# The final 256-to-1 layer moved from two accumulating matmuls to VectorE weighting and a ones-vector matmul

A Trainium2 kernel in raw Bass, reviewed for correctness before it was run.

## The reference

~~~python
import numpy as np
import jax
import jax.numpy as jnp
def _softmax(x, axis=-1):
    return jax.nn.softmax(x, axis=axis)
def _gelu(x):
    return jax.nn.gelu(x, approximate=True)
def _silu(x):
    return jax.nn.silu(x)
def _sigmoid(x):
    return jax.nn.sigmoid(x)
def _layernorm(x, axis=-1, eps=1e-05):
    m = jnp.mean(x, axis=axis, keepdims=True)
    v = jnp.var(x, axis=axis, keepdims=True)
    return (x - m) / jnp.sqrt(v + eps)
def _scatter_add(tgt, idx, src, axis=0):
    return tgt.at[idx].add(src)
def _segment_sum(src, seg, n):
    return jax.ops.segment_sum(src, seg, n)
kernel_name = 'mk_dlrm_tower_d1_rec_r8_a82cc0'
def setup_inputs(seed: int=0):
    np.random.seed(seed)
    _w = jnp.asarray
    def _rec_inputs():
        import jax
        import jax.numpy as jnp
        _tk = jax.random.key(seed)
        ids = jnp.stack([jax.random.randint(jax.random.fold_in(_tk, 200 + f), (2048,), 0, v, jnp.int32) for f, v in enumerate([1000, 1000, 12500, 1250, 125000, 1250, 1250, 1000, 12500, 1000, 12500, 1000, 12500, 1000, 1000, 12500, 1000, 12500, 1000, 1000, 12500, 1250, 12500, 1000, 1000, 1000])], axis=1)
        tbl_0 = 0.05 * jax.random.normal(jax.random.fold_in(_tk, 500 + 0), (1000, 128), jnp.float32)
        tbl_1 = 0.05 * jax.random.normal(jax.random.fold_in(_tk, 500 + 1), (1000, 128), jnp.float32)
        tbl_2 = 0.05 * jax.random.normal(jax.random.fold_in(_tk, 500 + 2), (12500, 128), jnp.float32)
        tbl_3 = 0.05 * jax.random.normal(jax.random.fold_in(_tk, 500 + 3), (1250, 128), jnp.float32)
        tbl_4 = 0.05 * jax.random.normal(jax.random.fold_in(_tk, 500 + 4), (125000, 128), jnp.float32)
        tbl_5 = 0.05 * jax.random.normal(jax.random.fold_in(_tk, 500 + 5), (1250, 128), jnp.float32)
        tbl_6 = 0.05 * jax.random.normal(jax.random.fold_in(_tk, 500 + 6), (1250, 128), jnp.float32)
        tbl_7 = 0.05 * jax.random.normal(jax.random.fold_in(_tk, 500 + 7), (1000, 128), jnp.float32)
        tbl_8 = 0.05 * jax.random.normal(jax.random.fold_in(_tk, 500 + 8), (12500, 128), jnp.float32)
        tbl_9 = 0.05 * jax.random.normal(jax.random.fold_in(_tk, 500 + 9), (1000, 128), jnp.float32)
        tbl_10 = 0.05 * jax.random.normal(jax.random.fold_in(_tk, 500 + 10), (12500, 128), jnp.float32)
        tbl_11 = 0.05 * jax.random.normal(jax.random.fold_in(_tk, 500 + 11), (1000, 128), jnp.float32)
        tbl_12 = 0.05 * jax.random.normal(jax.random.fold_in(_tk, 500 + 12), (12500, 128), jnp.float32)
        tbl_13 = 0.05 * jax.random.normal(jax.random.fold_in(_tk, 500 + 13), (1000, 128), jnp.float32)
        tbl_14 = 0.05 * jax.random.normal(jax.random.fold_in(_tk, 500 + 14), (1000, 128), jnp.float32)
        tbl_15 = 0.05 * jax.random.normal(jax.random.fold_in(_tk, 500 + 15), (12500, 128), jnp.float32)
        tbl_16 = 0.05 * jax.random.normal(jax.random.fold_in(_tk, 500 + 16), (1000, 128), jnp.float32)
        tbl_17 = 0.05 * jax.random.normal(jax.random.fold_in(_tk, 500 + 17), (12500, 128), jnp.float32)
        tbl_18 = 0.05 * jax.random.normal(jax.random.fold_in(_tk, 500 + 18), (1000, 128), jnp.float32)
        tbl_19 = 0.05 * jax.random.normal(jax.random.fold_in(_tk, 500 + 19), (1000, 128), jnp.float32)
        tbl_20 = 0.05 * jax.random.normal(jax.random.fold_in(_tk, 500 + 20), (12500, 128), jnp.float32)
        tbl_21 = 0.05 * jax.random.normal(jax.random.fold_in(_tk, 500 + 21), (1250, 128), jnp.float32)
        tbl_22 = 0.05 * jax.random.normal(jax.random.fold_in(_tk, 500 + 22), (12500, 128), jnp.float32)
        tbl_23 = 0.05 * jax.random.normal(jax.random.fold_in(_tk, 500 + 23), (1000, 128), jnp.float32)
        tbl_24 = 0.05 * jax.random.normal(jax.random.fold_in(_tk, 500 + 24), (1000, 128), jnp.float32)
        tbl_25 = 0.05 * jax.random.normal(jax.random.fold_in(_tk, 500 + 25), (1000, 128), jnp.float32)
        _rk = jax.random.fold_in(_tk, 7)
        r_dense_features = -0.000520686 + 1.00062 * jax.random.normal(jax.random.fold_in(_rk, 101), (2048, 128), jnp.float32)
        W_top1 = 0.0405887 * jax.random.normal(jax.random.fold_in(_tk, 801), (607, 512), jnp.float32)
        W_top2 = 0.0441942 * jax.random.normal(jax.random.fold_in(_tk, 802), (512, 256), jnp.float32)
        W_top3 = 0.0625 * jax.random.normal(jax.random.fold_in(_tk, 803), (256, 1), jnp.float32)
        b_top1 = jnp.zeros((512,), jnp.float32)
        b_top2 = jnp.zeros((256,), jnp.float32)
        return (r_dense_features, ids, tbl_0, tbl_1, tbl_2, tbl_3, tbl_4, tbl_5, tbl_6, tbl_7, tbl_8, tbl_9, tbl_10, tbl_11, tbl_12, tbl_13, tbl_14, tbl_15, tbl_16, tbl_17, tbl_18, tbl_19, tbl_20, tbl_21, tbl_22, tbl_23, tbl_24, tbl_25, W_top1, b_top1, W_top2, b_top2, W_top3)
    r_dense_features, ids, tbl_0, tbl_1, tbl_2, tbl_3, tbl_4, tbl_5, tbl_6, tbl_7, tbl_8, tbl_9, tbl_10, tbl_11, tbl_12, tbl_13, tbl_14, tbl_15, tbl_16, tbl_17, tbl_18, tbl_19, tbl_20, tbl_21, tbl_22, tbl_23, tbl_24, tbl_25, W_top1, b_top1, W_top2, b_top2, W_top3 = _rec_inputs()
    def _L0_rec_setup():
        import jax, jax.numpy as jnp
        import numpy as np
        B, F, D = (2048, 26, 128)
        key = jax.random.key(seed)
        k1, k2 = jax.random.split(key)
        dense_features = jax.random.normal(k1, (B, D), dtype=jnp.float32)
        sparse_values = jax.random.normal(k2, (B, F, D), dtype=jnp.float32)
        return {'dense_features': dense_features, 'sparse_values': sparse_values}
    _L0_rec_all = _L0_rec_setup()
    _L0_rec_in = {k: v for k, v in _L0_rec_all.items() if k in ()}
    del _L0_rec_all
    return {'r_dense_features': r_dense_features, 'ids': ids, 'tbl_0': tbl_0, 'tbl_1': tbl_1, 'tbl_2': tbl_2, 'tbl_3': tbl_3, 'tbl_4': tbl_4, 'tbl_5': tbl_5, 'tbl_6': tbl_6, 'tbl_7': tbl_7, 'tbl_8': tbl_8, 'tbl_9': tbl_9, 'tbl_10': tbl_10, 'tbl_11': tbl_11, 'tbl_12': tbl_12, 'tbl_13': tbl_13, 'tbl_14': tbl_14, 'tbl_15': tbl_15, 'tbl_16': tbl_16, 'tbl_17': tbl_17, 'tbl_18': tbl_18, 'tbl_19': tbl_19, 'tbl_20': tbl_20, 'tbl_21': tbl_21, 'tbl_22': tbl_22, 'tbl_23': tbl_23, 'tbl_24': tbl_24, 'tbl_25': tbl_25, 'W_top1': W_top1, 'b_top1': b_top1, 'W_top2': W_top2, 'b_top2': b_top2, 'W_top3': W_top3}
def reference(r_dense_features, ids, tbl_0, tbl_1, tbl_2, tbl_3, tbl_4, tbl_5, tbl_6, tbl_7, tbl_8, tbl_9, tbl_10, tbl_11, tbl_12, tbl_13, tbl_14, tbl_15, tbl_16, tbl_17, tbl_18, tbl_19, tbl_20, tbl_21, tbl_22, tbl_23, tbl_24, tbl_25, W_top1, b_top1, W_top2, b_top2, W_top3):
    import jax
    import jax.numpy as jnp
    def _L0_rec_ref(dense_features, sparse_values):
        import jax, jax.numpy as jnp
        import numpy as np
        B, F, D = (2048, 26, 128)
        sd = jnp.einsum('bfd,bd->bf', sparse_values, dense_features)
        ss = jnp.einsum('bfd,bgd->bfg', sparse_values, sparse_values)
        iu, ju = jnp.triu_indices(F, k=1)
        pairs = ss[:, iu, ju]
        return jnp.concatenate([dense_features, sd, pairs], axis=1)
    e = jnp.stack([tbl_0[ids[:, 0]], tbl_1[ids[:, 1]], tbl_2[ids[:, 2]], tbl_3[ids[:, 3]], tbl_4[ids[:, 4]], tbl_5[ids[:, 5]], tbl_6[ids[:, 6]], tbl_7[ids[:, 7]], tbl_8[ids[:, 8]], tbl_9[ids[:, 9]], tbl_10[ids[:, 10]], tbl_11[ids[:, 11]], tbl_12[ids[:, 12]], tbl_13[ids[:, 13]], tbl_14[ids[:, 14]], tbl_15[ids[:, 15]], tbl_16[ids[:, 16]], tbl_17[ids[:, 17]], tbl_18[ids[:, 18]], tbl_19[ids[:, 19]], tbl_20[ids[:, 20]], tbl_21[ids[:, 21]], tbl_22[ids[:, 22]], tbl_23[ids[:, 23]], tbl_24[ids[:, 24]], tbl_25[ids[:, 25]]], axis=1)
    z = _L0_rec_ref(r_dense_features, e)
    z = z.reshape(z.shape[0], -1)
    h = jnp.concatenate([z, r_dense_features], axis=1)
    h = jnp.maximum(h @ W_top1 + b_top1, 0.0)
    h = jnp.maximum(h @ W_top2 + b_top2, 0.0)
    y = h @ W_top3
    return y
_drawn_inputs = setup_inputs
def setup_inputs(seed=0):
    import zlib
    import numpy as np
    out = dict(_drawn_inputs(seed))
    spreads = {'b_top1': (0.0, 0.1), 'b_top2': (0.0, 0.1)}
    factors = {}
    for name, (base, spread) in spreads.items():
        noise = np.random.default_rng([zlib.crc32(name.encode()), seed]).standard_normal(out[name].shape)
        drawn = base * np.exp(spread * noise) if base else spread * noise
        out[name] = jnp.asarray(drawn.astype(out[name].dtype))
    for name, factor in factors.items():
        out[name] = (out[name] * factor).astype(out[name].dtype)
    return out
~~~

## The kernel before

This version passed the check below.

~~~python
from contextlib import ExitStack
import concourse.bass as bass
from concourse import mybir
F32 = mybir.dt.float32
F32R = mybir.dt.float32r
I32 = mybir.dt.int32
U32 = mybir.dt.uint32
ALU = mybir.AluOpType
ACT = mybir.ActivationFunctionType
P = 128
BATCH = 2048
D = 128
NF = 26
GROUP = 256
NGROUP = BATCH // GROUP
TILES = GROUP // P
NJ, NP = 4, 64
NQ = NP // TILES
SLOTS = NF + 1
ROWS = NJ * SLOTS - 1
VOCAB = [1000, 1000, 12500, 1250, 125000, 1250, 1250, 1000, 12500, 1000, 12500, 1000, 12500,
         1000, 1000, 12500, 1000, 12500, 1000, 1000, 12500, 1250, 12500, 1000, 1000, 1000]
NX = 7
SMALL = 1000
VC = 8
VP = SMALL // VC
PICKED = [f for f in range(NF) if VOCAB[f] == SMALL][:NX]
GATHERED = [f for f in range(NF) if f not in PICKED]
NG = len(GATHERED)
ORDER = GATHERED + PICKED
MAIN = [range(0, 12, 2), range(1, 12, 2)]
REST = [range(12, NF, 2), range(13, NF, 2)]
def runs(slots):
    return sum(NF - s for s in slots)
NMAIN, NREST = [runs(m) for m in MAIN], [runs(r) for r in REST]
CHUNK = [NMAIN[0], NMAIN[1], NP + NREST[1]]
ZCOLS = NMAIN[0] + CHUNK[2]
REST_ROWS = [(0, NP), (NP, CHUNK[2])]
OFF = [runs(MAIN[s % 2][:s // 2]) if s in MAIN[s % 2] else
       NMAIN[0] + NP * (s % 2) + runs(range(REST[s % 2][0], s, 2)) for s in range(NF)]
H1, H2 = 512, 256
M1, M2 = H1 // P, H2 // P
RING = 3
STAGE = 3
HALF = (NX + 1) // 2
TRUNS = [(s, min(4, NG + 1 - s)) for s in range(0, NG + 1, 4)]
TUNITS = [(t, s, n) for t in range(TILES) for s, n in TRUNS]
GUNITS = NP // 4
GTUNITS = [list(range(s, min(s + 8, NF), 2)) for s in range(0, NF, 8)]
PICK_UNITS = [list(range(k, min(k + 2, NX))) for k in range(0, NX, 2)]
FILL = {"G": [0], "L1X": [], "GT": [1, 2], "ZT": [3, 4], "L1": [5], "L2": [6]}
NT = len(TRUNS)
T_FILL = {"L1": range(NT // 2), "L2": range(NT // 2, NT)}
PROLOGUE_T = [range(0), range(0), range(0, 2), range(2, 3), range(3, 4), range(4, NT), range(0)]
LATE = 5
MIDDLE = 2
E0, E1, G0, G1, T0, T1, H0, H1B = range(8)
BANK = {("PICK", u): (E0, E1)[u % 2] for u in range(len(PICK_UNITS))}
BANK |= {("T", u): (T0, T1, G0, G1)[u % 4] for u in range(NT)}
BANK |= {("G", u): (T0, T1, G0, G1)[u % 4] for u in range(GUNITS)}
BANK |= {("T", u): (E0, E1, H0, H1B)[(u - NT) % 4] for u in range(NT, 2 * NT)}
BANK |= {("GT", u): (T0, T1, G0, G1)[u % 4] for u in range(len(GTUNITS))}
BANK |= {("ZT", 0): T0, ("ZT", 1): T1, ("L1", 0): H0, ("L1", 1): H1B, ("L2", 0): H0, ("L2", 1): H1B, ("L3", 0): H0}
USES = list(BANK)
AHEAD = (GUNITS // TILES - 2, GUNITS // TILES - 2)
BEFORE = {use: sum(BANK[o] == BANK[use] for o in USES[:n]) for n, use in enumerate(USES)}
PER_GROUP = [sum(BANK[o] == b for o in USES) for b in range(8)]
FULL_BEFORE = {use: sum(BANK[o] == BANK[use] and o[0] != "PICK" for o in USES[:n]) for n, use in enumerate(USES)}
FULL_PER_GROUP = [sum(BANK[o] == b and o[0] != "PICK" for o in USES) for b in range(8)]
def gram_steps(units):
    steps = []
    for u in units:
        steps += [(v, j) for v, j in ((u, 3), (u - 1, 1), (u, 2), (u - 1, 0)) if v in units]
    return steps + [(units[-1], 1), (units[-1], 0)]
GRAM_STEPS = [gram_steps(range(n)) + gram_steps(range(n, GUNITS)) for n in AHEAD]
def build(nc, dense, idx, rows, gathered_tables, picked_tables, w1p, w1a, w1b, b1, w2, b2, w3,
          ident_in, vid_in, y):
    with ExitStack() as ctx:
        def sb(name, shape, dt=F32):
            return ctx.enter_context(nc.sbuf_tensor(name, shape, dt))
        def sem(name):
            return ctx.enter_context(nc.semaphore(name))
        idx_sb = [sb(f"idx{h}", [P, TILES, NG], U32) for h in (0, 1)]
        dense_sb = [sb(f"dense{h}", [P, TILES, D]) for h in (0, 1)]
        rows_sb = [sb(f"rows{q}", [P, HALF, GROUP], I32) for q in (0, 1)]
        E = sb("E", [P, 2 * TILES, NG, D])
        ET = sb("ET", [P, NP, NJ, SLOTS])
        shared = sb("shared", [P, max(STAGE * VC * D, NF * NP + NJ * ZCOLS)])
        raw = shared[:, 0:STAGE * VC * D].rearrange("p (n m) -> p n m", n=STAGE)
        G = shared[0:ROWS, 0:NF * NP].rearrange("q (f p) -> q f p", p=NP)
        Z = shared[:, NF * NP:NF * NP + NJ * ZCOLS].rearrange("p (j m) -> p j m", j=NJ)
        y_row = sb("y_row", [1, 2, GROUP])
        table_hi = sb("table_hi", [P, NX, VC * D], F32R)
        table_lo = sb("table_lo", [P, NX, VC * D], F32R)
        onehot = sb("onehot", [P, RING, VC, GROUP], F32R)
        zT_hi = sb("zT_hi", [P, len(CHUNK), GROUP], F32R)
        zT_lo = sb("zT_lo", [P, len(CHUNK), GROUP], F32R)
        xT_hi = sb("xT_hi", [P, GROUP], F32R)
        xT_lo = sb("xT_lo", [P, GROUP], F32R)
        h1T = sb("h1T", [P, M1, GROUP])
        h2T = sb("h2T", [P, M2, GROUP])
        ident = sb("ident", [P, P])
        vid = sb("vid", [P, VC])
        w1p_hi = sb("w1p_hi", [P, len(CHUNK), H1], F32R)
        w1p_lo = sb("w1p_lo", [P, len(CHUNK), H1], F32R)
        w1d_hi = sb("w1d_hi", [P, H1], F32R)
        w1d_lo = sb("w1d_lo", [P, H1], F32R)
        w1_raw = E[:, 2 * TILES - 1, :, :].rearrange("p a b -> p (a b)")
        w1p_raw = w1_raw[:, 0:len(CHUNK) * H1].rearrange("p (c m) -> p c m", c=len(CHUNK))
        w1a_raw = w1_raw[:, 3 * H1:4 * H1]
        w1b_raw = h1T[:, 0:2, :].rearrange("p a b -> p (a b)")
        w2_sb = sb("w2_sb", [P, M1, H2])
        w3_sb = sb("w3_sb", [P, M2])
        b1_sb = sb("b1_sb", [P, M1])
        b2_sb = sb("b2_sb", [P, M2])
        bank = [ctx.enter_context(nc.psum_tensor(f"bank_{n}", [P, 512], F32))
                for n in ("E0", "E1", "G0", "G1", "T0", "T1", "H0", "H1")]
        consts_loaded = sem("consts_loaded")
        weights_loaded = sem("weights_loaded")
        w1_loaded = sem("w1_loaded")
        idx_loaded = [sem(f"idx_loaded{h}") for h in (0, 1)]
        dense_loaded = [sem(f"dense_loaded{h}") for h in (0, 1)]
        rows_loaded = [sem(f"rows_loaded{q}") for q in (0, 1)]
        raw_loaded = [sem(f"raw_loaded{n}") for n in range(STAGE)]
        gathered = [[sem(f"gathered{n}_{k}") for k in range(len(TRUNS))] for n in range(2 * TILES)]
        hi_ready = sem("hi_ready")
        lo_ready = sem("lo_ready")
        w1d_sum = sem("w1d_sum")
        w1_hi_ready = sem("w1_hi_ready")
        w1_ready = sem("w1_ready")
        z_hi_ready = sem("z_hi_ready")
        x_lo_ready = sem("x_lo_ready")
        onehot_ready = sem("onehot_ready")
        onehot_used = sem("onehot_used")
        bank_full = [sem(f"bank_full{b}") for b in range(8)]
        bank_empty = [sem(f"bank_empty{b}") for b in range(8)]
        pe_turns = sem("pe_turns")
        pool_turns = sem("pool_turns")
        block_copied = sem("block_copied")
        y_stored = [sem(f"y_stored{h}") for h in (0, 1)]
        block = ctx.enter_context(nc.Block())
        def wait_empty(eng, use, i, h):
            b = BANK[use]
            eng.wait_ge(bank_empty[b], i * (2 * PER_GROUP[b]) + (h * PER_GROUP[b] + BEFORE[use] + 1))
        def wait_copied(eng, uses, i, h):
            for use in {BANK[u]: u for u in uses}.values():
                b = BANK[use]
                eng.wait_ge(bank_empty[b], i * (2 * PER_GROUP[b]) + (h * PER_GROUP[b] + BEFORE[use] + 2))
        def wait_full(eng, use, i, h):
            b = BANK[use]
            n = FULL_PER_GROUP[b]
            eng.wait_ge(bank_full[b], i * (2 * n) + (h * n + FULL_BEFORE[use] + 1))
        def picked(i, h, k):
            return i * (2 * NX) + (h * NX + k + 1)
        def blocks_until(h, step):
            return sum(j > 0 for _, j in GRAM_STEPS[h][:GRAM_STEPS[h].index(step) + 1])
        def zt_main():
            return bank[BANK["ZT", 0]][0:NMAIN[0], :].rearrange("m (j a p) -> m a j p", j=NJ, a=2)
        def zt_rest(a):
            r0, r1 = REST_ROWS[a]
            return bank[BANK["ZT", 1]][r0:r1, :].rearrange("m (j a p) -> m a j p", j=NJ, a=2)[:, a, :, :]
        def group_no(i, h):
            return i * 2 + h
        def et_slots(tile, s, n):
            return ET[:, NQ * tile:NQ * (tile + 1), :, s:s + n].rearrange("d q j f -> d f j q")
        @block.sync
        def _(sync):
            def load_gather_inputs(i, h):
                g = group_no(i, h)
                sync.dma_start(idx_sb[h][:, :, :],
                               idx[bass.ds(g * TILES, TILES), :, :].rearrange("t p f -> p t f")
                               ).then_inc(idx_loaded[h], 16)
                sync.dma_start(dense_sb[h][:, :, :],
                               dense[bass.ds(g * TILES, TILES), :, :].rearrange("t p d -> p t d")
                               ).then_inc(dense_loaded[h], 16)
            def load_rows(i, h, first=False):
                for q in (0, 1):
                    tables = range(q * HALF, min((q + 1) * HALF, NX))
                    if not first:
                        sync.wait_ge(onehot_ready, picked(i, h - 1, tables[-1]))
                    src = rows[:, tables[0]:tables[-1] + 1, bass.ds(group_no(i, h) * GROUP, GROUP)]
                    sync.dma_start(rows_sb[q][:, 0:len(tables), :], src.to_broadcast([P, len(tables), GROUP])
                                   ).then_inc(rows_loaded[q], 16)
            def load_raw(n):
                if n >= STAGE:
                    sync.wait_ge(lo_ready, n - STAGE + 1)
                src = picked_tables[n].rearrange("(p c) d -> p (c d)", c=VC)
                for a, b in ((0, 112), (112, VP)):
                    sync.dma_start(raw[a:b, n % STAGE, :], src[a:b, :]).then_inc(raw_loaded[n % STAGE], 16)
            load_gather_inputs(0, 0)
            load_raw(0)
            load_rows(0, 0, first=True)
            load_raw(1)
            load_raw(2)
            load_gather_inputs(0, 1)
            for n in range(3, NX):
                load_raw(n)
            load_rows(0, 1)
            with sync.Fori(1, NGROUP // 2) as i:
                for h in (0, 1):
                    wait_full(sync, ("T", len(TUNITS) - 1), i - 1, h)
                    load_gather_inputs(i, h)
                    load_rows(i, h)
            for h in (0, 1):
                sync.wait_ge(y_stored[h], NGROUP // 2 * 16 + 1)
        @block.gpsimd
        def _(pool):
            with pool.Fori(0, NGROUP // 2) as i:
                for h in (0, 1):
                    pool.wait_ge(idx_loaded[h], i * 16 + 16)
                    pool.sem_inc(pool_turns, 1)
                    for t in range(TILES):
                        if (h, t) == (1, TILES - 1):
                            pool.wait_ge(w1_ready, 1)
                        for run, (s, n) in enumerate(TRUNS):
                            for table in range(max(s, 1) - 1, s + n - 1):
                                pool.indirect_dma_start(
                                    out=E[:, h * TILES + t, table, :], out_offset=None,
                                    in_=gathered_tables[table],
                                    in_offset=bass.IndirectOffsetOnAxis(ap=idx_sb[h][:, t, table:table + 1], axis=0),
                                ).then_inc(gathered[h * TILES + t][run], 16)
        @block.tensor
        def _(pe):
            def pick(k, i, h, first=False):
                use = ("PICK", k // 2)
                pe.wait_ge(onehot_ready, picked(i, h, k))
                if k % 2 == 0 and not first:
                    wait_empty(pe, use, i, h)
                for c in range(VC):
                    for part in (table_hi, table_lo):
                        last = nc.tensor.matmul(
                            bank[BANK[use]][:, (k % 2) * GROUP:(k % 2 + 1) * GROUP],
                            part[0:VP, k, c * D:(c + 1) * D], onehot[0:VP, k % RING, c, :],
                            start=(c == 0 and part is table_hi), stop=(c == VC - 1 and part is table_lo))
                last.then_inc(onehot_used, 1)
            def fill(stage, i, h, more):
                if more:
                    for k in FILL[stage]:
                        pick(k, i, h + 1)
                    transpose_rows(T_FILL.get(stage, ()), i, h + 1)
            def transpose_rows(units, i, h):
                i, h = (i + 1, 0) if h == 2 else (i, h)
                for u in units:
                    t, s, n = TUNITS[u]
                    if s == 0:
                        pe.wait_ge(dense_loaded[h], i * 16 + 16)
                    tables = n - (s == 0)
                    pe.wait_ge(gathered[h * TILES + t][s // 4], i * (16 * tables) + 16 * tables)
                    wait_empty(pe, ("T", u), i, h)
                    b = BANK["T", u]
                    for k in range(n):
                        src = dense_sb[h][:, t, :] if s + k == 0 else E[:, h * TILES + t, s + k - 1, :]
                        last = nc.tensor.transpose(bank[b][:, k * P:(k + 1) * P], src, ident[:, :])
                    last.then_inc(bank_full[b], 1)
            def gram(units, i, h):
                for u in units:
                    t, first = divmod(u, GUNITS // TILES)
                    if u == 0:
                        wait_copied(pe, [("PICK", n) for n in range(len(PICK_UNITS))], i, h)
                    if first == 0:
                        wait_copied(pe, [("T", n) for n, unit in enumerate(TUNITS) if unit[0] == t], i, h)
                    b = BANK["G", u]
                    wait_empty(pe, ("G", u), i, h)
                    for k in range(4):
                        p = 4 * u + k
                        last = nc.tensor.matmul(
                            bank[b][0:ROWS, k * NJ * NF:(k + 1) * NJ * NF].rearrange("m (j f) -> m j f", j=NJ),
                            ET[:, p, :, :].rearrange("d j s -> d (j s)")[:, 1:], ET[:, p, :, 0:NF],
                            start=True, stop=True)
                    last.then_inc(bank_full[b], 1)
            def l1_out(m):
                return bank[BANK["L1", m // 2]][:, (m % 2) * GROUP:(m % 2 + 1) * GROUP]
            def group(i, h, more=True):
                gram(range(AHEAD[h]), i, h)
                transpose_rows(range(NT, 2 * NT), i, h)
                gram(range(AHEAD[h], GUNITS), i, h)
                fill("G", i, h, more)
                pe.wait_ge(weights_loaded, 16 * 4)
                pe.wait_ge(w1_ready, 1)
                pe.wait_ge(x_lo_ready, i * 2 + (h + 1))
                for u in (0, 1):
                    wait_empty(pe, ("L1", u), i, h)
                    for m in (2 * u, 2 * u + 1):
                        for n, (w, x) in enumerate(((w1d_hi, xT_hi), (w1d_hi, xT_lo), (w1d_lo, xT_hi))):
                            nc.tensor.matmul(l1_out(m), w[:, m * P:(m + 1) * P], x[:, :],
                                             start=(m % 2 == 0 and n == 0), stop=False)
                fill("L1X", i, h, more)
                wait_copied(pe, [("G", u) for u in range(GUNITS)], i, h)
                for u, slots in enumerate(GTUNITS):
                    b = BANK["GT", u]
                    wait_empty(pe, ("GT", u), i, h)
                    pe.sem_inc(pe_turns, 1)
                    for k, s in enumerate(slots):
                        last = nc.tensor.transpose(bank[b][:, k * NJ * SLOTS:k * NJ * SLOTS + ROWS],
                                                   G[:, s:s + 2, :].rearrange("q f p -> q (f p)"),
                                                   ident[0:ROWS, 0:ROWS])
                    last.then_inc(bank_full[b], 1)
                fill("GT", i, h, more)
                wait_copied(pe, [("GT", u) for u in range(len(GTUNITS))], i, h)
                pe.sem_inc(pe_turns, 1)
                for u, (c0, n) in enumerate(((0, NMAIN[0]), (NMAIN[0], CHUNK[2]))):
                    b = BANK["ZT", u]
                    for j in range(NJ):
                        last = nc.tensor.transpose(bank[b][0:n, j * P:(j + 1) * P], Z[:, j, c0:c0 + n], ident[:, :])
                    last.then_inc(bank_full[b], 1)
                fill("ZT", i, h, more)
                pe.wait_ge(z_hi_ready, i * 4 + (2 * h + 1))
                for m in range(M1):
                    cols = slice(m * P, (m + 1) * P)
                    for c, n in enumerate(CHUNK):
                        if (m, c) == (0, 2):
                            pe.wait_ge(z_hi_ready, i * 4 + (2 * h + 2))
                        for w in (w1p_hi, w1p_lo):
                            nc.tensor.matmul(l1_out(m), w[0:n, c, cols], zT_hi[0:n, c, :], start=False, stop=False)
                    if m == 0:
                        wait_copied(pe, [("ZT", 0), ("ZT", 1)], i, h)
                    for c, n in enumerate(CHUNK):
                        last = nc.tensor.matmul(l1_out(m), w1p_hi[0:n, c, cols], zT_lo[0:n, c, :], start=False,
                                                stop=(m % 2 == 1 and c == len(CHUNK) - 1))
                    if m % 2:
                        last.then_inc(bank_full[BANK["L1", m // 2]], 1)
                fill("L1", i, h, more)
                for u in range(M2):
                    b = BANK["L2", u]
                    for c in range(M1):
                        if u == 0 and c % 2 == 0:
                            wait_copied(pe, [("L1", c // 2)], i, h)
                        last = nc.tensor.matmul(bank[b][:, 0:GROUP], w2_sb[:, c, u * P:(u + 1) * P], h1T[:, c, :],
                                                start=(c == 0), stop=(c == M1 - 1))
                    last.then_inc(bank_full[b], 1)
                fill("L2", i, h, more)
                b = BANK["L3", 0]
                for c in range(M2):
                    wait_copied(pe, [("L2", c)], i, h)
                    last = nc.tensor.matmul(bank[b][0:1, 0:GROUP], w3_sb[:, c:c + 1], h2T[:, c, :],
                                            start=(c == 0), stop=(c == M2 - 1))
                last.then_inc(bank_full[b], 1)
            for k in range(NX):
                pe.wait_ge(lo_ready, k + 1)
                pick(k, 0, 0, first=(k // 2 < 2))
                if k == 0:
                    pe.wait_ge(consts_loaded, 16 * 2)
                transpose_rows(PROLOGUE_T[k], 0, 0)
            with pe.Fori(0, NGROUP // 2 - 1) as i:
                group(i, 0)
                group(i, 1)
            group(NGROUP // 2 - 1, 0)
            group(NGROUP // 2 - 1, 1, more=False)
        @block.scalar
        def _(act):
            def copy_rows(units, i, h):
                i, h = (i + 1, 0) if h == 2 else (i, h)
                for u in units:
                    if TUNITS[u][1] // 4 % 2:
                        continue
                    t, s, n = TUNITS[u]
                    b = BANK["T", u]
                    wait_full(act, ("T", u), i, h)
                    if s == 0:
                        nc.scalar.activation(xT_hi[:, :].rearrange("d (j t q) -> d j t q", j=NJ, t=TILES)[:, :, t, :],
                                             bank[b][:, 0:P].rearrange("d (j q) -> d j q", j=NJ), ACT.Copy)
                    nc.scalar.activation(et_slots(t, s, n),
                                         bank[b][:, 0:n * P].rearrange("d (f j q) -> d f j q", f=n, j=NJ),
                                         ACT.Copy).then_inc(bank_empty[b], 1)
            def copy_picked(unit, i, h):
                ks = PICK_UNITS[unit]
                b = BANK["PICK", unit]
                act.wait_ge(onehot_used, picked(i, h, ks[-1]))
                s, n = NG + 1 + ks[0], len(ks)
                nc.scalar.activation(ET[:, :, :, s:s + n].rearrange("d p j f -> d f j p"),
                                     bank[b][:, 0:n * GROUP].rearrange("d (f j p) -> d f j p", f=n, j=NJ),
                                     ACT.Copy).then_inc(bank_empty[b], 1)
            def fill(stage, i, h, more):
                if more:
                    for unit, ks in enumerate(PICK_UNITS):
                        if ks[-1] in FILL[stage]:
                            copy_picked(unit, i, h + 1)
                    copy_rows(T_FILL.get(stage, ()), i, h + 1)
            def copy_gram(units, i, h):
                for u, j in gram_steps(units):
                    b = BANK["G", u]
                    rows = SLOTS * j + NF
                    src = bank[b][0:rows, 0:4 * NJ * NF].rearrange("m (k j f) -> m k j f", k=4, j=NJ)
                    if j == NJ - 1:
                        wait_full(act, ("G", u), i, h)
                    else:
                        act.wait_ge(block_copied, i * (2 * (NJ - 1) * GUNITS)
                                    + (h * (NJ - 1) * GUNITS + blocks_until(h, (u, j + 1))))
                    nc.scalar.activation(G[0:rows, :, 4 * u:4 * u + 4].rearrange("m f k -> m k f"), src[:, :, j, :],
                                         ACT.Copy).then_inc(block_copied if j else bank_empty[b], 1)
            def group(i, h, more=True):
                copy_gram(range(AHEAD[h]), i, h)
                copy_rows(range(NT, 2 * NT), i, h)
                copy_gram(range(AHEAD[h], GUNITS), i, h)
                fill("G", i, h, more)
                fill("L1X", i, h, more)
                for u, slots in enumerate(GTUNITS):
                    b = BANK["GT", u]
                    wait_full(act, ("GT", u), i, h)
                    for k, s in enumerate(slots):
                        for a in (0, 1):
                            src = bank[b][NP * a:NP * (a + 1), k * NJ * SLOTS:(k + 1) * NJ * SLOTS].rearrange(
                                "p (j f) -> p j f", j=NJ)
                            last = nc.scalar.activation(
                                Z[NP * a:NP * (a + 1), :, OFF[s + a]:OFF[s + a] + NF - s - a],
                                src[:, :, s + a:NF], ACT.Copy)
                    last.then_inc(bank_empty[b], 1)
                fill("GT", i, h, more)
                wait_full(act, ("ZT", 0), i, h)
                n = NMAIN[0]
                nc.scalar.activation(zT_hi[0:n, 0:2, :].rearrange("m a (j p) -> m a j p", j=NJ),
                                     zt_main(), ACT.Copy).then_inc(z_hi_ready, 1)
                wait_full(act, ("ZT", 1), i, h)
                for a, (r0, r1) in enumerate(REST_ROWS):
                    last = nc.scalar.activation(zT_hi[r0:r1, 2, :].rearrange("m (j p) -> m j p", j=NJ),
                                                zt_rest(a), ACT.Copy)
                last.then_inc(z_hi_ready, 1)
                fill("ZT", i, h, more)
                b = BANK["L1", 0]
                wait_full(act, ("L1", 0), i, h)
                for m in (0, 1):
                    last = nc.scalar.activation(h1T[:, m, :], bank[b][:, m * GROUP:(m + 1) * GROUP], ACT.Relu,
                                                bias=b1_sb[:, m:m + 1])
                last.then_inc(bank_empty[b], 1)
                fill("L1", i, h, more)
                b = BANK["L2", 0]
                wait_full(act, ("L2", 0), i, h)
                nc.scalar.activation(h2T[:, 0, :], bank[b][:, 0:GROUP], ACT.Relu,
                                     bias=b2_sb[:, 0:1]).then_inc(bank_empty[b], 1)
                fill("L2", i, h, more)
                b = BANK["L3", 0]
                wait_full(act, ("L3", 0), i, h)
                act.wait_ge(y_stored[h], i * 16 + 1)
                nc.scalar.activation(y_row[:, h, :].rearrange("a (t j q) -> a j t q", t=TILES, j=NJ),
                                     bank[b][0:1, 0:GROUP].rearrange("a (j t q) -> a j t q", j=NJ, t=TILES),
                                     ACT.Copy).then_inc(bank_empty[b], 1)
                wait_copied(act, [("L3", 0)], i, h)
                act.dma_start(y[bass.ds(group_no(i, h) * GROUP, GROUP)].rearrange("(a s) -> a s", a=1),
                              y_row[:, h, :]).then_inc(y_stored[h], 16)
            act.dma_start(vid[:, :], vid_in).then_inc(consts_loaded, 16)
            act.dma_start(ident[:, :], ident_in).then_inc(consts_loaded, 16)
            for b in range(8):
                act.sem_inc(bank_empty[b], 1)
            for h in (0, 1):
                act.sem_inc(y_stored[h], 1)
            act.dma_start(b1_sb[:, :], b1).then_inc(weights_loaded, 16)
            act.dma_start(b2_sb[:, :], b2).then_inc(weights_loaded, 16)
            act.dma_start(w3_sb[:, :], w3).then_inc(weights_loaded, 16)
            for n in range(NX):
                act.wait_ge(raw_loaded[n % STAGE], 32 * (n // STAGE + 1))
                nc.scalar.activation(table_hi[0:VP, n, :], raw[0:VP, n % STAGE, :], ACT.Copy).then_inc(hi_ready, 1)
                if n == 1:
                    act.dma_start(w1p_raw[:, :, :], w1p.rearrange("(c p) m -> p c m", p=P)).then_inc(w1_loaded, 16)
                    act.dma_start(w1a_raw, w1a).then_inc(w1_loaded, 16)
                    act.dma_start(w1b_raw, w1b).then_inc(w1_loaded, 16)
                    act.dma_start(w2_sb[:, :, :], w2.rearrange("(c p) m -> p c m", p=P)).then_inc(weights_loaded, 16)
                if n == NX - 2:
                    act.wait_ge(w1_loaded, 16 * 3)
                    nc.scalar.activation(w1p_hi[:, :, :], w1p_raw[:, :, :], ACT.Copy).then_inc(w1_hi_ready, 1)
                for unit, ks in enumerate(PICK_UNITS):
                    if ks[-1] == n - 1:
                        copy_picked(unit, 0, 0)
                if n > 0:
                    copy_rows(PROLOGUE_T[n - 1], 0, 0)
            copy_picked(len(PICK_UNITS) - 1, 0, 0)
            copy_rows(PROLOGUE_T[NX - 1], 0, 0)
            act.wait_ge(w1d_sum, 1)
            nc.scalar.activation(w1d_hi[:, :], w1a_raw, ACT.Copy).then_inc(w1_hi_ready, 1)
            with act.Fori(0, NGROUP // 2 - 1) as i:
                group(i, 0)
                group(i, 1)
            group(NGROUP // 2 - 1, 0)
            group(NGROUP // 2 - 1, 1, more=False)
        @block.vector
        def _(dve):
            def make_onehot(k, i, h, first=False):
                q = k // HALF
                if k % HALF == 0:
                    dve.wait_ge(rows_loaded[q], i * 32 + 16 * (h + 1))
                if k >= RING:
                    dve.wait_ge(onehot_used, picked(i, h, k - RING))
                elif not first:
                    dve.wait_ge(onehot_used, picked(i, h - 1, k + RING if k + RING < NX else k))
                for c in range(VC):
                    last = nc.vector.tensor_scalar(onehot[0:VP, k % RING, c, :], rows_sb[q][0:VP, k % HALF, :],
                                                   vid[0:VP, c:c + 1], None, op0=ALU.is_equal)
                last.then_inc(onehot_ready, 1)
            def copy_rows(units, i, h):
                i, h = (i + 1, 0) if h == 2 else (i, h)
                for u in units:
                    if TUNITS[u][1] // 4 % 2 == 0:
                        continue
                    t, s, n = TUNITS[u]
                    b = BANK["T", u]
                    wait_full(dve, ("T", u), i, h)
                    nc.vector.tensor_copy(et_slots(t, s, n),
                                          bank[b][:, 0:n * P].rearrange("d (f j q) -> d f j q", f=n, j=NJ)
                                          ).then_inc(bank_empty[b], 1)
            def group(i, h, more=True):
                if more:
                    for k in range(MIDDLE):
                        make_onehot(k, i, h + 1)
                copy_rows(range(NT, 2 * NT), i, h)
                wait_copied(dve, [("T", u) for u, (_, s, _) in enumerate(TUNITS) if s == 0], i, h)
                nc.vector.tensor_tensor(xT_lo[:, :].rearrange("d (j p) -> d j p", j=NJ),
                                        ET[:, :, :, 0].rearrange("d p j -> d j p"),
                                        xT_hi[:, :].bitcast(F32).rearrange("d (j p) -> d j p", j=NJ),
                                        op=ALU.subtract).then_inc(x_lo_ready, 1)
                if more:
                    for k in range(MIDDLE, LATE):
                        make_onehot(k, i, h + 1)
                dve.wait_ge(z_hi_ready, i * 4 + (2 * h + 1))
                n = NMAIN[0]
                nc.vector.tensor_tensor(zT_lo[0:n, 0:2, :].rearrange("m a (j p) -> m a j p", j=NJ), zt_main(),
                                        zT_hi[0:n, 0:2, :].bitcast(F32).rearrange("m a (j p) -> m a j p", j=NJ),
                                        op=ALU.subtract).then_inc(bank_empty[BANK["ZT", 0]], 1)
                dve.wait_ge(z_hi_ready, i * 4 + (2 * h + 2))
                for a, (r0, r1) in enumerate(REST_ROWS):
                    last = nc.vector.tensor_tensor(zT_lo[r0:r1, 2, :].rearrange("m (j p) -> m j p", j=NJ), zt_rest(a),
                                                   zT_hi[r0:r1, 2, :].bitcast(F32).rearrange("m (j p) -> m j p", j=NJ),
                                                   op=ALU.subtract)
                last.then_inc(bank_empty[BANK["ZT", 1]], 1)
                if more:
                    for k in range(LATE, NX):
                        make_onehot(k, i, h + 1)
                b = BANK["L1", 1]
                wait_full(dve, ("L1", 1), i, h)
                for m in (2, 3):
                    last = nc.vector.tensor_scalar(h1T[:, m, :], bank[b][:, (m - 2) * GROUP:(m - 1) * GROUP],
                                                   b1_sb[:, m:m + 1], 0.0, op0=ALU.add, op1=ALU.max)
                last.then_inc(bank_empty[b], 1)
                if more:
                    copy_rows(T_FILL["L1"], i, h + 1)
                b = BANK["L2", 1]
                wait_full(dve, ("L2", 1), i, h)
                nc.vector.tensor_scalar(h2T[:, 1, :], bank[b][:, 0:GROUP], b2_sb[:, 1:2], 0.0,
                                        op0=ALU.add, op1=ALU.max).then_inc(bank_empty[b], 1)
                if more:
                    copy_rows(T_FILL["L2"], i, h + 1)
            dve.wait_ge(consts_loaded, 32)
            for n in range(NX):
                make_onehot(n, 0, 0, first=True)
                dve.wait_ge(hi_ready, n + 1)
                nc.vector.tensor_tensor(table_lo[0:VP, n, :], raw[0:VP, n % STAGE, :],
                                        table_hi[0:VP, n, :].bitcast(F32), op=ALU.subtract).then_inc(lo_ready, 1)
                if n > 0:
                    copy_rows(PROLOGUE_T[n - 1], 0, 0)
            copy_rows(PROLOGUE_T[NX - 1], 0, 0)
            dve.wait_ge(w1_loaded, 16 * 3)
            nc.vector.tensor_tensor(w1a_raw, w1a_raw, w1b_raw, op=ALU.add).then_inc(w1d_sum, 1)
            dve.wait_ge(lo_ready, NX)
            nc.vector.memset(Z[:, :, :], 0.0)
            dve.wait_ge(w1_hi_ready, 1)
            nc.vector.tensor_tensor(w1p_lo[:, :, :], w1p_raw[:, :, :], w1p_hi[:, :, :].bitcast(F32), op=ALU.subtract)
            dve.wait_ge(w1_hi_ready, 2)
            nc.vector.tensor_tensor(w1d_lo[:, :], w1a_raw, w1d_hi[:, :].bitcast(F32),
                                    op=ALU.subtract).then_inc(w1_ready, 1)
            with dve.Fori(0, NGROUP // 2 - 1) as i:
                group(i, 0)
                group(i, 1)
            group(NGROUP // 2 - 1, 0)
            group(NGROUP // 2 - 1, 1, more=False)
def _pair_row(a, b):
    f, g = min(a, b), max(a, b)
    return D + NF + f * (2 * NF - f - 1) // 2 + g - f - 1
def kernel(**inputs):
    import numpy as np
    import concourse.bacc as bacc
    from concourse.bass_utils import run_bass_kernel_spmd
    ids = np.ascontiguousarray(inputs["ids"])
    w1 = np.ascontiguousarray(inputs["W_top1"])
    w1p = np.zeros((len(CHUNK) * P, H1), w1.dtype)
    for a in range(NF):
        pairs = [D + ORDER[b] if a == 0 else _pair_row(ORDER[a - 1], ORDER[b]) for b in range(a, NF)]
        if a in MAIN[a % 2]:
            first = P * (a % 2) + OFF[a]
        else:
            first = 2 * P + OFF[a] - NMAIN[0]
        w1p[first:first + len(pairs)] = w1[pairs]
    vid = (VC * np.arange(P)[:, None] + np.arange(VC)[None, :]).astype(np.float32)
    host = {
        "dense": np.ascontiguousarray(inputs["r_dense_features"]).reshape(BATCH // P, P, D),
        "idx": np.ascontiguousarray(ids[:, GATHERED]).reshape(BATCH // P, P, NG),
        "rows": np.ascontiguousarray(ids[:, PICKED].T.reshape(NX, NGROUP, TILES, NJ, NQ).transpose(0, 1, 3, 2, 4)
                                     ).reshape(1, NX, BATCH),
        "w1p": w1p,
        "w1a": np.ascontiguousarray(w1[:D]),
        "w1b": np.ascontiguousarray(w1[-D:]),
        "b1": np.ascontiguousarray(np.asarray(inputs["b_top1"]).reshape(M1, P).T),
        "w2": np.ascontiguousarray(inputs["W_top2"]),
        "b2": np.ascontiguousarray(np.asarray(inputs["b_top2"]).reshape(M2, P).T),
        "w3": np.ascontiguousarray(np.asarray(inputs["W_top3"]).reshape(M2, P).T),
        "ident": np.eye(P, dtype=np.float32),
        "vid": vid,
    }
    for f in range(NF):
        host[f"tbl_{f}"] = np.ascontiguousarray(inputs[f"tbl_{f}"])
    nc = bacc.Bacc("TRN2", target_bir_lowering=False, num_devices=1)
    ap = {k: nc.dram_tensor(f"in_{k}", a.shape, mybir.dt.from_np(a.dtype), kind="ExternalInput").ap()
          for k, a in host.items()}
    y = nc.dram_tensor("y", (BATCH,), F32, kind="ExternalOutput").ap()
    build(nc, ap["dense"], ap["idx"].bitcast(U32), ap["rows"],
          [ap[f"tbl_{f}"] for f in GATHERED], [ap[f"tbl_{f}"] for f in PICKED],
          ap["w1p"], ap["w1a"], ap["w1b"], ap["b1"], ap["w2"], ap["b2"], ap["w3"], ap["ident"], ap["vid"], y)
    r = run_bass_kernel_spmd(nc, [{f"in_{k}": a for k, a in host.items()}], core_ids=[0])
    return r.results[0]["y"].reshape(BATCH, 1)
~~~

## The change

The last layer used two TensorE matmuls against the two columns of `w3_sb`, accumulated in PSUM. The new version has VectorE multiply both halves of `h2T` by their per-partition `w3_sb` column and add them in place. TensorE then sums over partitions with one matmul against a column of ones. This halves the TensorE work of the layer, and two new semaphores, `h2_first` and `h2_weighted`, order the VectorE steps and hand the sum to TensorE.

~~~diff
--- before.py
+++ after.py
@@ -98,8 +98,9 @@
         xT_hi = sb("xT_hi", [P, GROUP], F32R)
         xT_lo = sb("xT_lo", [P, GROUP], F32R)
         h1T = sb("h1T", [P, M1, GROUP])
         h2T = sb("h2T", [P, M2, GROUP])
+        ones = sb("ones", [P, 1])
         ident = sb("ident", [P, P])
         vid = sb("vid", [P, VC])
         w1p_hi = sb("w1p_hi", [P, len(CHUNK), H1], F32R)
         w1p_lo = sb("w1p_lo", [P, len(CHUNK), H1], F32R)
@@ -136,8 +137,10 @@
         bank_empty = [sem(f"bank_empty{b}") for b in range(8)]
         pe_turns = sem("pe_turns")
         pool_turns = sem("pool_turns")
         block_copied = sem("block_copied")
+        h2_first = sem("h2_first")
+        h2_weighted = sem("h2_weighted")
         y_stored = [sem(f"y_stored{h}") for h in (0, 1)]
         block = ctx.enter_context(nc.Block())
         def wait_empty(eng, use, i, h):
             b = BANK[use]
@@ -328,14 +331,12 @@
                         last = nc.tensor.matmul(bank[b][:, 0:GROUP], w2_sb[:, c, u * P:(u + 1) * P], h1T[:, c, :],
                                                 start=(c == 0), stop=(c == M1 - 1))
                     last.then_inc(bank_full[b], 1)
                 fill("L2", i, h, more)
+                pe.wait_ge(h2_weighted, i * 2 + (h + 1))
                 b = BANK["L3", 0]
-                for c in range(M2):
-                    wait_copied(pe, [("L2", c)], i, h)
-                    last = nc.tensor.matmul(bank[b][0:1, 0:GROUP], w3_sb[:, c:c + 1], h2T[:, c, :],
-                                            start=(c == 0), stop=(c == M2 - 1))
-                last.then_inc(bank_full[b], 1)
+                nc.tensor.matmul(bank[b][0:1, 0:GROUP], ones[:, :], h2T[:, 1, :], start=True, stop=True
+                                 ).then_inc(bank_full[b], 1)
             for k in range(NX):
                 pe.wait_ge(lo_ready, k + 1)
                 pick(k, 0, 0, first=(k // 2 < 2))
                 if k == 0:
@@ -530,14 +531,22 @@
                                                    b1_sb[:, m:m + 1], 0.0, op0=ALU.add, op1=ALU.max)
                 last.then_inc(bank_empty[b], 1)
                 if more:
                     copy_rows(T_FILL["L1"], i, h + 1)
+                wait_copied(dve, [("L2", 0)], i, h)
+                nc.vector.tensor_scalar(h2T[:, 0, :], h2T[:, 0, :], w3_sb[:, 0:1], None, op0=ALU.mult
+                                        ).then_inc(h2_first, 1)
                 b = BANK["L2", 1]
                 wait_full(dve, ("L2", 1), i, h)
                 nc.vector.tensor_scalar(h2T[:, 1, :], bank[b][:, 0:GROUP], b2_sb[:, 1:2], 0.0,
                                         op0=ALU.add, op1=ALU.max).then_inc(bank_empty[b], 1)
+                dve.wait_ge(h2_first, i * 2 + (h + 1))
+                wait_copied(dve, [("L2", 1)], i, h)
+                nc.vector.scalar_tensor_tensor(h2T[:, 1, :], h2T[:, 1, :], w3_sb[:, 1:2], h2T[:, 0, :],
+                                               op0=ALU.mult, op1=ALU.add).then_inc(h2_weighted, 1)
                 if more:
                     copy_rows(T_FILL["L2"], i, h + 1)
+            nc.vector.memset(ones[:, :], 1.0)
             dve.wait_ge(consts_loaded, 32)
             for n in range(NX):
                 make_onehot(n, 0, 0, first=True)
                 dve.wait_ge(hi_ready, n + 1)
~~~

## The check

The check is the build for the chip, then a run in the instruction-level simulator with its race detector on. The run must end, and the outputs must be finite and agree with the reference within bounds. The ways it can end:

A. it passes
B. a data race: two accesses to the same memory (SBUF, PSUM or DRAM) that nothing orders, a PSUM bank conflict among them
C. a semaphore race: a wait that different increments can meet, or an increment or clear that is not ordered with a wait and can change what the wait sees
D. deadlock or hang: instructions wait on each other for ever, whether the build finds the cycle, the simulator stops, or the run times out
E. NaN or inf turns up in an output or on the way
F. wrong values: finite, but they differ from the reference by more than the check allows
G. a read of memory that was never written or still holds another tile's data, or an access out of bounds
H. the build refuses the kernel: no space, an operand or instruction that the hardware rules do not allow, or a check of the builder such as low-precision accumulation
I. the chip stops the program with an error

## The review, before the run

**`h2T[:, 0, :]`.** ScalarE writes it and increments `bank_empty[H0]`. VectorE runs `wait_copied(dve, [("L2", 0)], i, h)` before scaling it in place. H0 serves T unit 7, L1/0, L2/0 and L3, so `PER_GROUP` is 4 and `BEFORE["L2", 0]` is 2. The first wait is for 4: the initial 1, then T7, L1/0 and L2/0, all from ScalarE. ScalarE's fifth increment is L3, which cannot come before `h2_weighted`, so no other increment can meet the wait. ScalarE overwrites this half in the next group only after `wait_full(act, ("L3", 0), i, h)`, and that matmul follows `scalar_tensor_tensor`, its last reader.

**`h2T[:, 1, :]`.** VectorE writes, rereads and rewrites it. The Trainium skill's VectorE page says that program order does not make a same-engine read-after-write safe, so waits are needed here.
- Both are present: `dve.wait_ge(h2_first, i * 2 + (h + 1))` for the scaled half and `wait_copied(dve, [("L2", 1)], i, h)` for the ReLU result.
- H1B has three uses per group (T8, L1/1, L2/1), all copied by VectorE. The first wait is 2 + 2 = 4, reached by the initial 1 plus three.
- The next group's write waits for L2/1 full, which TensorE posts after the earlier L3 matmul.

**New counters.** `h2_first` and `h2_weighted` each rise once per group, eight times in all. The waits `i * 2 + (h + 1)` run 1 to 6 in the loop, where `i` is 0 to 2, then 7 and 8 with `i = 3`. VectorE cannot run a group ahead, because it needs TensorE's next L2 result.

**`ones`.** The memset has no increment of its own. TensorE reads `ones` after `h2_weighted`, which a much later VectorE instruction posts. The passing version already relies on such in-order completion: the `Z` memset, `w1p_lo` and the first seven writes of each one-hot are covered by a later increment. The tensor is filled on all 128 partitions.

**PSUM H0 at L3.** The direct TensorE waits on L2/0 and L2/1 are gone. `h2_weighted` follows VectorE's waits on both copies, so ScalarE has finished reading H0 before `start=True` overwrites it. `bank_full[H0]` still gets one increment from L3, so the `FULL_PER_GROUP` counts hold.

**`w3_sb` on VectorE.** VectorE has no direct wait on the load. TensorE waits `weights_loaded` at 64, all four DMAs, before L1, and the L1 and L2 results lead to VectorE. `b1_sb` and `b2_sb` were already protected this way.

**Deadlock.** VectorE now waits for ScalarE's L2/0 copy before handling L2/1.
- That copy needs TensorE's L2/0 and ScalarE's `fill("L1")`. They need pick 5, T units 0 and 1 and the L1 copies, and everything VectorE owes them comes earlier in its stream.
- TensorE's `fill("L2")` runs before the `h2_weighted` wait. It needs one-hot 6, made earlier, and bank T0 emptied of unit 0 by ScalarE.
- VectorE's delayed copy of T unit 3 is not needed for T4 or L3. No cycle closes.

**Operands and space.** `scalar_tensor_tensor` takes output, `in0`, scalar, `in1`. Both tensor inputs and the pointer scalar start at partition 0, and the in-place operands coincide exactly. SBUF use sums to about 208,756 bytes per partition, against about 212,992 usable, so `ones` fits.

**Numerics.** Computing `h2_1 * w3_1 + h2_0 * w3_0` per partition and then summing 128 partitions is the same dot product. All operands are F32, with no narrowing to F32R. The output stays `[1, 256]`, so the column order seen by `y_row` is unchanged.

**Least trusted place.** The in-place VectorE chain from L2 to `h2_weighted` deserves the least trust, because it replaces TensorE's direct bank waits with transitive ordering. Each edge is closed by a quoted wait.

Chances: A 93%, B 2%, C 1%, D 1%, E 0.5%, F 1%, G 0.5%, H 1%, I 0%.
Forecast: A

## The result

The version passed the check.

## Which parts matter

Each of these was run through the same check:

- the change without its part at lines 332 to 337 (from `b = BANK["L3", 0]`) of the kernel before: failed with a data race ("RaceCondition: Single-core race (core 0) / READ(h2T) without proper synchronization with prior op WRITE(h2T) which is DVE instruction #136, but this READ is only synchronized with DVE instructions through #134. / Prior Instruction I-3534 : DVE TensorScalarPtr wait:S[bank_empty6]>=R[DVE_tmp_3455] out=[dt.float32@h2T_set:[[512, 128], [1, 256]]] in=[dt.float32@h2T_set:[[512, 128], [1, 256]], dt.float32@w3_sb_set:[[2, 128], [1, 1]]] op0=AluOpType.mult reverse0=False op1=AluOpType.bypass reverse1=False apply_transpose=False is_tensor_scalar_addr=False is_scal")
- the change without its part at lines 538 to 540 (from `if more:`) of the kernel before: deadlocked ("DeadlockException: Deadlock detected! / simulate(): machine quiescent with 10 timeline(s) still parked — deadlock: /   core 0 I-1059: parked on DeviceAcquire { device: Engine { engine: PE, component: WAIT_STAGE }, role: OTHER, parts: DeviceParts { mask: 65535, mode: 0 } }")

## Why

**Handover of `h2T` to TensorE.** The old L3 loop waited with `wait_copied(pe, [("L2", c)], i, h)`, so TensorE could read a half as soon as its ReLU copy was done. After the change, VectorE still rewrites both halves after those copies. The new TensorE wait is `pe.wait_ge(h2_weighted, i * 2 + (h + 1))`. Its increment sits on `scalar_tensor_tensor`, the last VectorE writer of `h2T[:, 1, :]` and the last reader of `h2T[:, 0, :]`.

The run without the TensorE part decides this. It failed with a race: "READ(h2T) without proper synchronization with prior op WRITE(h2T)". The write it names is a VectorE `mult` with `w3_sb` that waits on `bank_empty6`, which is H0. That is the in-place scaling of the first half. The old wait on H0 is met by ScalarE's copy, and VectorE's write after that copy is unordered with the read. The new wait must have been left out too in that run, since with it TensorE would have been ordered after this write.

**The increment exists and arrives.** In TensorE's stream the wait stands after `fill("L2", i, h, more)` and before the L3 matmul. In VectorE's stream the only increment of `h2_weighted` stands after the L2/1 ReLU and before `copy_rows(T_FILL["L2"], i, h + 1)`. With the part at lines 538 to 540 left out, that increment is gone. TensorE then waits for a count nobody raises, ScalarE's L3 copy waits for TensorE, and the run deadlocked; of the 10 parked timelines the one printed is held acquiring PE's `WAIT_STAGE`. The tool text does not name the semaphore; that link is read from the code. The line range also spans the `memset` of `ones`, so the run says nothing separate about that line.

**Counts.** `h2_first` and `h2_weighted` rise once per group. The waits are for 1 to 6 over the three loop trips, then 7 and 8 in the tail. VectorE cannot post the next increment of either early: `h2_first` first needs the next group's L2/0 copy and `h2_weighted` its L2/1, and TensorE issues both of those products after the current L3.

**VectorE's own chain.** `wait_copied(dve, [("L2", 0)], i, h)` waits for 4 on H0 in the first group: the initial 1, then T7, L1/0 and L2/0, all from ScalarE. The fifth increment is L3's, which lies behind `h2_weighted`. `dve.wait_ge(h2_first, ...)` and `wait_copied(dve, [("L2", 1)], i, h)` cover the two same-engine read-after-writes, which the Trainium skill's VectorE page says program order does not make safe. Dropping either `wait_copied`, or moving the `h2_weighted` increment to the first scaling, would open a read of unfinished data (not run). The `h2_first` wait may be redundant: the L2/1 ReLU stands between the scaling and `scalar_tensor_tensor`, and `wait_copied(dve, [("L2", 1)], i, h)` already waits for that later VectorE instruction (not run).

**PSUM H0.** L3 overwrites the bank that held L2/0. VectorE waited on that copy before it posted `h2_weighted`, so TensorE inherits the order. L3 still increments `bank_full` once, so the other waits keep their values.

**Values.** The sum over partitions of `h2_0 * w3_0 + h2_1 * w3_1` is the same dot product in another order, all in F32. The pass shows the difference is within bounds; its size is not shown.

**Not settled.** No run isolates the `ones` memset, the `h2_first` wait or either VectorE `wait_copied`. Whether the change makes the kernel faster is not shown either.

## On a chip

No chip run is shown. The `ones` memset is ordered before TensorE's read only by later VectorE increments, and the two in-place `h2T` steps rest on exactly coinciding operands; the simulator accepted both. This rests on the code. On overlapping operands, the Trainium skill's VectorE page measures wrong results for a copy with partial overlap and gives no measurement of exact overlap, so nothing shown speaks against the exact overlap used here, and nothing shown measures it.

## The review in hindsight

The review was right. The deciding step was to replace the removed direct waits by an inherited order: "`h2_weighted` follows VectorE's waits on both copies, so ScalarE has finished reading H0 before `start=True` overwrites it." It also named the in-place VectorE chain from L2 to `h2_weighted` as the place of least trust. Both runs with a part left out failed along that chain, one at the handover to TensorE and one at the missing increment.

The count work held too. H0 is `bank_empty6` in the tool text, and the review had traced its four uses and the wait for 4. Its deadlock paragraph placed `fill("L2")` before the `h2_weighted` wait and found no cycle, which the pass agrees with.

Its arguments for `ones` and for the waits inside VectorE's stream were not tested one by one, so the pass supports them only together. No real flaw in the steps is visible.

## What to carry to other kernels

When a new engine rewrites a buffer in place between a producer and an old consumer, move the consumer's wait to the new last writer. The old "copied" semaphore is still met, but only by the earlier producer, and the run that kept the old consumer raced there. Check that every new wait has the increments it counts, in whichever stream they stand, since leaving out the part that holds the `h2_weighted` increment deadlocked the run. When direct bank waits are removed, show that the new semaphore is posted after waits on the same copies.
